# Four-layer graph network over sorted edges using segmented vector scans

A Trainium2 kernel in raw Bass, and a series of changes to it. Each change is traced through the code, then its result is given.

Edges are handled in batches of 512 (`BE`), 208 batches in all, and each layer's edge phase pipelines them over `SLOTS = 4` slots with `pipeline`, which calls each stage at its own lag. In `edges_attention` the sync queue loads seeds and masks, gpsimd gathers key and value rows, and the tensor engine transposes them into PSUM and forms head scores. The vector engine spreads the query, finds a running maximum, and scans the softmax numerator `num` and denominator `den` along each destination's edges, carrying the last column of a batch into the next through `start`. The scalar engine computes `prob` with `exps` and stores the transposed sums. The engines are ordered by semaphores, most of which rise once per batch, while those of the DMAs rise by 16 per transfer and are kept per slot: `need(sem, n)` waits for n + 1, and `room(sem, n, depth)` waits for n - depth + 1.

## The inputs

The reference program's inputs, by name, type and shape:

~~~text
x: float32 [6250, 128]
src: int32 [106250]
dst: int32 [106250]
edge_weight: float32 [106250]
L0_gnn_weight: float32 [256, 128]
L1_gnn_W1: float32 [257, 128]
L1_gnn_b1: float32 [128]
L1_gnn_W2: float32 [128, 128]
L1_gnn_b2: float32 [128]
L1_gnn_U1: float32 [256, 128]
L1_gnn_c1: float32 [128]
L1_gnn_U2: float32 [128, 128]
L1_gnn_c2: float32 [128]
L2_gnn_mlp_w1: float32 [256, 64]
L2_gnn_mlp_b1: float32 [64]
L2_gnn_mlp_w2: float32 [64, 1]
L2_gnn_mlp_b2: float32 [1]
L2_gnn_conv_w: float32 [128, 128]
L2_gnn_conv_b: float32 [128]
L3_gnn_Wq: float32 [128, 128]
L3_gnn_bq: float32 [128]
L3_gnn_Wk: float32 [128, 128]
L3_gnn_bk: float32 [128]
L3_gnn_Wv: float32 [128, 128]
L3_gnn_bv: float32 [128]
L3_gnn_Wskip: float32 [128, 128]
L3_gnn_bskip: float32 [128]
L3_gnn_Wbeta: float32 [384, 1]
~~~

## The kernel

This version passes the check below. Parts that the changes do not touch are left out, as marked.

~~~python
from contextlib import ExitStack
import numpy as np
import concourse.bass as bass
from concourse import mybir
F32 = mybir.dt.float32
I32 = mybir.dt.int32
BF16 = mybir.dt.bfloat16
ALU = mybir.AluOpType
ACT = mybir.ActivationFunctionType
AX = mybir.AxisListType.X
P = 128
N, E, D = 6250, 106250, 128
HID = 64
HEADS, HEAD = 4, 32
BT = 4
BE = BT * P
SLOTS = 4
TILES = -(-E // (P * BT * SLOTS)) * BT * SLOTS
BATCHES = TILES // BT
EP = TILES * P
NT = -(-N // (P * BT)) * BT
NP = NT * P
NB = NT // BT
NSLOTS = 3
FAR = -3.0e38
EPS = 1e-5
W3 = D + HEADS
def need(eng, sem, n):
    eng.wait_ge(sem, n + 1)
def room(eng, sem, n, depth):
    if isinstance(n, int) and n < depth:
        return
    eng.wait_ge(sem, n - depth + 1)
def landed(eng, sems, k, r, dmas=1):
    eng.wait_ge(sems[k], 16 * dmas * (r + 1))
# ... lines 36 to 39 left out
def pipeline(eng, count, slots, stages):
    lag_max = max(lag for lag, _ in stages)
    head = -(-(lag_max + slots) // slots)
    rounds = count // slots
    def step(r0, k0, peeled):
        for lag, f in stages:
            q = k0 - lag
            k, r = q % slots, r0 + q // slots
            n = r * slots + k
            if peeled and not 0 <= n < count:
                continue
            f(n, k, r)
    for s in range(min(head, rounds) * slots):
        step(s // slots, s % slots, True)
    if rounds > head:
        with eng.Fori(head, rounds) as i:
            for k0 in range(slots):
                step(i, k0, False)
    for s in range(max(rounds, 0) * slots, count + lag_max):
        step(s // slots, s % slots, True)
class Phase:
    def __init__(self, nc, name):
        self.nc, self.name, self.sems, self.ctx = nc, name, [], ExitStack()
    def __enter__(self):
        return self
    def sb(self, name, shape, dtype=F32):
        return self.ctx.enter_context(self.nc.sbuf_tensor(f"{self.name}_{name}", shape, dtype))
    def ps(self, name, shape=(P, BE), dtype=F32):
        return self.ctx.enter_context(self.nc.psum_tensor(f"{self.name}_{name}", list(shape), dtype))
    def sem(self, name):
        s = self.nc.alloc_semaphore(name=f"{self.name}_{name}")
# ... lines 71 to 90 left out
def rows(tile):
    return tile.rearrange("p a b -> p (a b)")
def cols(t):
    return slice(t * P, (t + 1) * P)
def build(nc, d, out):
    with ExitStack() as ctx:
        def sb(name, shape, dtype=F32):
            return ctx.enter_context(nc.sbuf_tensor(name, shape, dtype))
        def dram(name, shape, dtype=F32):
            return nc.dram_tensor(name, shape, dtype, kind="Internal").ap()
# ... lines 101 to 122 left out
        g["w"], g["row"], g["wide"] = weights, rowsb, wide
        g["same"] = dram("same", [EP], BF16)
        g["fresh"] = dram("fresh", [EP], BF16)
        g["ends"] = dram("ends", [EP], BF16)
# ... lines 127 to 148 left out
def setup(nc, d, g):
# ... lines 150 to 175 left out
    with Phase(nc, "set") as ph:
# ... lines 177 to 199 left out
        def _(sp):
# ... lines 201 to 209 left out
            sp.wait_ge(s_mask, 1)
            sp.dma_start(chunk(g["same"]), g["same_c"][:, :]).then_inc(s_w, 16)
            sp.wait_ge(s_mask, 2)
            sp.dma_start(chunk(g["fresh"]), far[0][:, :]).then_inc(s_w, 16)
# ... lines 214 to 222 left out
        def _(act):
            act.wait_ge(s_zero, 1)
            seed = g["seed"].rearrange("(p c t) f -> c p (t f)", p=P, t=16)
            for c in range(TILES // 16):
                act.dma_start(seed[c], zero[:, :]).then_inc(s_fill, 16)
            def copy(n, k, r):
                need(act, s_tp, n)
                act.activation(g["xT"][:, bass.ds(n * BE, BE)], pT[k][:, :], ACT.Copy).then_inc(s_tc, 1)
            pipeline(act, NB, NSLOTS, [(0, copy)])
            act.wait_ge(s_fill, 16 * (TILES // 16))
        @block.tensor
        def _(pe):
            pe.wait_ge(s_id, 2)
            def turn(n, k, r):
                landed(pe, s_xs, k, r)
                room(pe, s_tc, n, NSLOTS)
                for t in range(BT):
                    m = pe.transpose(pT[k][:, cols(t)], xs[k][:, t, :], g["ident"][:, :])
                m.then_inc(s_tp, 1)
            pipeline(pe, NB, NSLOTS, [(0, turn)])
        @block.gpsimd
        def _(gp):
            gp.memset(zero[:, :], 0.0).then_inc(s_zero, 1)
            gp.memset(g["ident"][:, :], 0.0).then_inc(s_id, 1)
            gp.wait_ge(s_id, 1)
            gp.affine_select(out=g["ident"][:, :], in_=g["ident"][:, :], compare_op=ALU.not_equal, fill=1.0, base=0,
                             pattern=[[-1, P]], channel_multiplier=1).then_inc(s_id, 1)
            gp.iota(ti[2][:, :], [[1, NT]], base=0, channel_multiplier=NT).then_inc(s_id, 1)
            gp.wait_ge(s_tiles, 1)
            def fetch(n, k, r):
                room(gp, s_cmp, n, NSLOTS)
                gp.tensor_copy(idx[k][:, :], tile_i[:, bass.ds(n * BT, BT)]).then_inc(s_ix, 1)
                need(gp, s_ix, n)
                gp.sem_inc(s_go, 1)
                for t in range(BT):
                    gp.indirect_dma_start(out=drow[k][:, t, :], out_offset=None, in_=d["dst_rows"],
                                          in_offset=bass.IndirectOffsetOnAxis(ap=idx[k][:, t:t + 1], axis=0)).then_inc(s_row[k], 16)
            pipeline(gp, NB, NSLOTS, [(0, fetch)])
# ... lines 261 to 318 left out
def gatherer(gp, table, gath, idx, s_gath, s_idx, s_go, s_free):
    def gather(n, k, r):
# ... lines 321 to 323 left out
        for t in range(BT):
            gp.indirect_dma_start(out=gath[k][:, t, :], out_offset=None, in_=table,
                                  in_offset=bass.IndirectOffsetOnAxis(ap=idx[k][:, t:t + 1], axis=0)).then_inc(s_gath[k], 16)
    pipeline(gp, BATCHES, SLOTS, [(0, gather)])
def indexer(v, g, idx, s_idx, s_gath):
    for k in range(SLOTS):
        v.tensor_copy(idx[k][:, :], g["src"][:, k * BT:(k + 1) * BT]).then_inc(s_idx, 1)
    def ahead(n, k, r):
        landed(v, s_gath, k, r, BT)
        v.tensor_copy(idx[k][:, :], g["src"][:, bass.ds((n + SLOTS) * BT, BT)]).then_inc(s_idx, 1)
    return ahead
def start_of(acc, n, k):
    return 0.0 if isinstance(n, int) and n == 0 else acc[(k - 1) % len(acc)][:, BE - 1:BE]
def edges_sum(nc, g, name, table, ew):
    with Phase(nc, name) as ph:
# ... lines 339 to 344 left out
        pB = [ph.ps(f"pB{k}") for k in range(2)]
        s_turn, s_scan, s_ret, s_back, s_scale = (ph.sem(n) for n in ("turn", "scan", "ret", "back", "scale"))
        s_mask, s_out = ph.slot_sems("mask", SLOTS), ph.slot_sems("out", SLOTS)
        run = g["run"].rearrange("(p t) f -> p t f", p=P)
# ... lines 349 to 351 left out
        def _(sp):
            def load(n, k, r):
                room(sp, s_scan, n, SLOTS)
                sp.dma_start(mask[k][:, :], g["same"][bass.ds(n * BE, BE)].unsqueeze(0).to_broadcast([P, BE])).then_inc(s_mask[k], 16)
            pipeline(sp, BATCHES, SLOTS, [(0, load)])
        @block.gpsimd
        def _(gp):
            gatherer(gp, table, gath, idx, s_gath, s_idx, s_go, s_free)
        @block.tensor
        def _(pe):
            def turn(n, k, r):
                if ew is None:
                    landed(pe, s_gath, k, r, BT)
                else:
                    need(pe, s_scale, n)
                room(pe, s_scan, n, 2)
                for t in range(BT):
                    rows_in = gath[k][:, t, :] if ew is None else scaled[k % 2][:, t, :]
                    m = pe.transpose(pT[k % 2][:, cols(t)], rows_in, g["ident"][:, :])
                m.then_inc(s_turn, 1)
            def ret(n, k, r):
                need(pe, s_scan, n)
                room(pe, s_back, n, 2)
                for t in range(BT):
                    m = pe.transpose(pB[k % 2][:, cols(t)], acc[k][:, cols(t)], g["ident"][:, :])
                m.then_inc(s_ret, 1)
            pipeline(pe, BATCHES, SLOTS, [(0, turn), (1, ret)])
        @block.vector
        def _(v):
            def scan(n, k, r):
                need(v, s_turn, n)
                landed(v, s_mask, k, r)
                room(v, s_ret, n, SLOTS)
                room(v, s_scan, n, 1)
                v.tensor_tensor_scan(acc[k][:, :], mask[k][:, :], pT[k % 2][:, :], start_of(acc, n, k),
                                     ALU.mult, ALU.add).then_inc(s_scan, 1)
            pipeline(v, BATCHES, SLOTS, [(0, scan), (0, indexer(v, g, idx, s_idx, s_gath))])
        @block.scalar
        def _(act):
            def scale(n, k, r):
                landed(act, s_gath, k, r, BT)
                room(act, s_turn, n, 2)
                for t in range(BT):
                    a = act.activation(scaled[k % 2][:, t, :], gath[k][:, t, :], ACT.Copy, scale=ew[:, bass.ds(n * BT + t, 1)])
                a.then_inc(s_scale, 1)
            def store(n, k, r):
                need(act, s_ret, n)
                stored(act, s_out, k, r)
                act.activation(rows(back[k][:, :, :]), pB[k % 2][:, :], ACT.Copy).then_inc(s_back, 1)
                need(act, s_back, n)
                act.dma_start(run[:, bass.ds(n * BT, BT), :], back[k][:, :, :]).then_inc(s_out[k], 16)
            pipeline(act, BATCHES, SLOTS, ([] if ew is None else [(0, scale)]) + [(2, store)])
            for k in range(SLOTS):
                act.wait_ge(s_out[k], 16 * BATCHES // SLOTS)
def mask_load(sp, table, mask, s_mask, s_free):
    def load(n, k, r):
        room(sp, s_free, n, SLOTS)
        sp.dma_start(mask[k][:, :], table[bass.ds(n * BE, BE)].unsqueeze(0).to_broadcast([P, BE])).then_inc(s_mask[k], 16)
    return load
def edges_max(nc, d, g):
    w = g["w"]
    with Phase(nc, "L1") as ph:
        gath, idx, s_gath, s_idx, s_go = edge_buffers(ph, D)
        slot = lambda name, width=BE, dtype=F32: [ph.sb(f"{name}{k}", [P, width], dtype) for k in range(SLOTS)]
        weight = ph.sb("weight", [P, TILES])
        same, fresh = slot("same", BE, BF16), slot("fresh", BE, BF16)
        seed, sent, dest, pre, hid, acc, back = (slot(n) for n in ("seed", "sent", "dest", "pre", "hid", "acc", "back"))
        pA = [ph.ps(f"pA{k}") for k in range(2)]
# ... lines 420 to 422 left out
        s_wt, s_sent, s_turn, s_turns, s_dest, s_pre, s_hid, s_msg, s_max, s_ret, s_back = (ph.sem(n) for n in
            ("wt", "sent", "turn", "turns", "dest", "pre", "hid", "msg", "max", "ret", "back"))
        s_same, s_fresh, s_seed, s_out = (ph.slot_sems(n, SLOTS) for n in ("same", "fresh", "seed", "out"))
        run = g["run"].rearrange("(p t) f -> p t f", p=P)
        seeds = g["seed"].rearrange("(p t) f -> p t f", p=P)
        block = ph.block()
        @block.sync
        def _(sp):
            sp.dma_start(weight[:, :], d["weight"]).then_inc(s_wt, 16)
            def load_seed(n, k, r):
                room(sp, s_turns, n, SLOTS)
                sp.dma_start(seed[k][:, :].rearrange("p (t f) -> p t f", t=BT), seeds[:, bass.ds(n * BT, BT), :]).then_inc(s_seed[k], 16)
            pipeline(sp, BATCHES, SLOTS, [(0, load_seed), (0, mask_load(sp, g["same"], same, s_same, s_dest)),
                                          (0, mask_load(sp, g["fresh"], fresh, s_fresh, s_max))])
        @block.gpsimd
        def _(gp):
            gatherer(gp, g["tab"], gath, idx, s_gath, s_idx, s_go, s_sent)
        @block.tensor
        def _(pe):
            def turn_seed(n, k, r):
                landed(pe, s_seed, k, r)
                room(pe, s_dest, n, 2)
                for t in range(BT):
                    m = pe.transpose(pS[k % 2][:, cols(t)], seed[k][:, cols(t)], g["ident"][:, :])
                m.then_inc(s_turns, 1)
            def turn(n, k, r):
                need(pe, s_sent, n)
                room(pe, s_pre, n, 2)
                for t in range(BT):
                    m = pe.transpose(pA[k % 2][:, cols(t)], sent[k][:, cols(t)], g["ident"][:, :])
                m.then_inc(s_turn, 1)
            def message(n, k, r):
                need(pe, s_hid, n)
                room(pe, s_max, n, 2)
                pe.matmul(pM[k % 2][:, :], w["W2"][:, :], hid[k][:, :], start=True, stop=True).then_inc(s_msg, 1)
            def ret(n, k, r):
                need(pe, s_max, n)
                room(pe, s_back, n, 2)
                for t in range(BT):
                    m = pe.transpose(pB[k % 2][:, cols(t)], acc[k][:, cols(t)], g["ident"][:, :])
                m.then_inc(s_ret, 1)
            pipeline(pe, BATCHES, SLOTS, [(0, turn_seed), (0, turn), (1, message), (2, ret)])
        @block.vector
        def _(v):
            def add_weight(n, k, r):
# ... lines 468 to 472 left out
                a.then_inc(s_sent, 1)
            def spread(n, k, r):
                need(v, s_turns, n)
                landed(v, s_same, k, r)
                room(v, s_dest, n, 1)
                room(v, s_pre, n, SLOTS)
                v.tensor_tensor_scan(dest[k][:, :], same[k][:, :], pS[k % 2][:, :], start_of(dest, n, k), ALU.mult, ALU.add).then_inc(s_dest, 1)
            def add_dest(n, k, r):
                need(v, s_turn, n)
# ... lines 482 to 490 left out
            v.wait_ge(s_wt, 16)
            ahead = indexer(v, g, idx, s_idx, s_gath)
            pipeline(v, BATCHES, SLOTS, [(0, add_weight), (0, ahead), (0, spread), (0, add_dest), (2, top)])
        @block.scalar
        def _(act):
            def relu(n, k, r):
                need(act, s_pre, n)
                room(act, s_msg, n, SLOTS)
                act.activation(hid[k][:, :], pre[k][:, :], ACT.Relu).then_inc(s_hid, 1)
            def store(n, k, r):
                need(act, s_ret, n)
                stored(act, s_out, k, r)
                act.activation(back[k][:, :], pB[k % 2][:, :], ACT.Copy).then_inc(s_back, 1)
                need(act, s_back, n)
                act.dma_start(run[:, bass.ds(n * BT, BT), :], back[k][:, :].rearrange("p (t f) -> p t f", t=BT)).then_inc(s_out[k], 16)
            pipeline(act, BATCHES, SLOTS, [(0, relu), (3, store)])
            for k in range(SLOTS):
                act.wait_ge(s_out[k], 16 * BATCHES // SLOTS)
def edges_gate(nc, g, z):
    w = g["w"]
    H = slice(0, HID)
    with Phase(nc, "L2a") as ph:
        gath, idx, s_gath, s_idx, s_go = edge_buffers(ph, HID)
        slot = lambda name, width=BE, dtype=F32, p=HID: [ph.sb(f"{name}{k}", [p, width], dtype) for k in range(SLOTS)]
        same, seed = slot("same", BE, BF16), slot("seed", BT * HID, F32, P)
        dest, pre, hid = (slot(n) for n in ("dest", "pre", "hid"))
        pA = [ph.ps(f"pA{k}") for k in range(2)]
        pS = [ph.ps(f"pS{k}") for k in range(2)]
        pZ = [ph.ps(f"pZ{k}") for k in range(2)]
        s_turn, s_turns, s_dest, s_pre, s_hid, s_dot, s_z, s_tgo = (ph.sem(n) for n in
            ("turn", "turns", "dest", "pre", "hid", "dot", "z", "tgo"))
        s_same, s_seed = (ph.slot_sems(n, SLOTS) for n in ("same", "seed"))
        seeds = g["seed"].rearrange("(p t) f -> p t f", p=P)
        block = ph.block()
        @block.sync
        def _(sp):
            def load_seed(n, k, r):
                room(sp, s_turns, n, SLOTS)
                sp.dma_start(seed[k][:, :].rearrange("p (t f) -> p t f", t=BT), seeds[:, bass.ds(n * BT, BT), 0:HID]).then_inc(s_seed[k], 16)
            def load_same(n, k, r):
                room(sp, s_dest, n, SLOTS)
                sp.dma_start(same[k][:, :], g["same"][bass.ds(n * BE, BE)].unsqueeze(0).to_broadcast([HID, BE])).then_inc(s_same[k], 16)
            pipeline(sp, BATCHES, SLOTS, [(0, load_seed), (0, load_same)])
        @block.gpsimd
        def _(gp):
            gatherer(gp, g["tab_h"], gath, idx, s_gath, s_idx, s_go, s_turn)
        @block.tensor
        def _(pe):
            def turn(n, k, r):
                landed(pe, s_seed, k, r)
                room(pe, s_dest, n, 2)
                pe.sem_inc(s_tgo, 1)
                for t in range(BT):
                    m = pe.transpose(pS[k % 2][H, cols(t)], seed[k][:, t * HID:(t + 1) * HID], g["ident"][:, :])
                m.then_inc(s_turns, 1)
                landed(pe, s_gath, k, r, BT)
                room(pe, s_pre, n, 2)
                pe.sem_inc(s_tgo, 1)
                for t in range(BT):
                    m = pe.transpose(pA[k % 2][H, cols(t)], gath[k][:, t, :], g["ident"][:, :])
                m.then_inc(s_turn, 1)
            def dot(n, k, r):
                need(pe, s_hid, n)
                room(pe, s_z, n, 2)
                for t in range(BT):
                    m = pe.matmul(pZ[k % 2][:, t:t + 1], hid[k][:, cols(t)], w["M2"][:, :], start=True, stop=True)
                m.then_inc(s_dot, 1)
            pipeline(pe, BATCHES, SLOTS, [(0, turn), (2, dot)])
        @block.vector
        def _(v):
            def spread(n, k, r):
                need(v, s_turns, n)
                landed(v, s_same, k, r)
                room(v, s_dest, n, 1)
                room(v, s_pre, n, SLOTS)
                v.tensor_tensor_scan(dest[k][:, :], same[k][:, :], pS[k % 2][H, :], start_of(dest, n, k), ALU.mult, ALU.add).then_inc(s_dest, 1)
            def add_dest(n, k, r):
                need(v, s_turn, n)
                need(v, s_dest, n)
                room(v, s_hid, n, SLOTS)
                v.tensor_tensor(pre[k][:, :], pA[k % 2][H, :], dest[k][:, :], ALU.add).then_inc(s_pre, 1)
            def keep(n, k, r):
                need(v, s_dot, n)
                v.tensor_copy(z[:, bass.ds(n * BT, BT)], pZ[k % 2][:, 0:BT]).then_inc(s_z, 1)
            ahead = indexer(v, g, idx, s_idx, s_gath)
            pipeline(v, BATCHES, SLOTS, [(0, spread), (0, add_dest), (0, ahead), (3, keep)])
        @block.scalar
        def _(act):
            def gelu(n, k, r):
                need(act, s_pre, n)
                room(act, s_dot, n, SLOTS)
                act.activation(hid[k][:, :], pre[k][:, :], ACT.Gelu).then_inc(s_hid, 1)
            pipeline(act, BATCHES, SLOTS, [(0, gelu)])
def degrees(nc, g, ew):
    with Phase(nc, "deg") as ph:
# ... lines 586 to 605 left out
        def _(act):
            act.activation(ew[:, :], ew[:, :], ACT.Sigmoid, bias=g["wide"]["m2"][:, 0:1]).then_inc(s_sig, 1)
            for j in range(wide_t):
                width = min(P, TILES - j * P)
                need(act, s_t, j)
                if j >= 2:
                    act.wait_ge(s_ld[j % 2], 16 * (j // 2))
                act.activation(lin[j % 2][0:width, :], pT[j % 2][0:width, 0:P], ACT.Copy).then_inc(s_lin, 1)
                need(act, s_lin, j)
                act.dma_start(g["ew"].rearrange("(t l) a -> t (l a)", l=P)[j * P:j * P + width, :], lin[j % 2][0:width, :]).then_inc(s_ld[j % 2], 16)
            for k in range(2):
                act.wait_ge(s_ld[k], 16 * len(range(k, wide_t, 2)))
            act.dma_start(c[:, :], g["ew"].rearrange("(p i) a -> p (i a)", p=P)).then_inc(s_c, 16)
            act.wait_ge(s_run, 1)
            act.dma_start(g["ew"].rearrange("(p i) a -> p (i a)", p=P), run[:, :]).then_inc(s_c, 16)
            act.wait_ge(s_c, 32)
            act.sem_inc(s_run, 1)
            act.wait_ge(s_deg, 1)
            act.activation(deg[:, :], deg[:, :], ACT.Sqrt).then_inc(s_deg, 1)
        @block.tensor
        def _(pe):
            pe.wait_ge(s_sig, 1)
            for j in range(wide_t):
                width = min(P, TILES - j * P)
                room(pe, s_lin, j, 2)
                pe.transpose(pT[j % 2][0:width, 0:P], ew[:, j * P:j * P + width], g["ident"][:, :]).then_inc(s_t, 1)
            pe.wait_ge(s_v, 2)
            pe.transpose(pE[0:1, 0:P], run[:, TILES - 1:TILES], g["ident"][:, :])
            pe.transpose(pE[0:1, P:2 * P], open_[:, TILES - 1:TILES], g["ident"][:, :]).then_inc(s_pe, 1)
            pe.wait_ge(s_v, 5)
            pe.matmul(pC[:, 0:1], carry[0:1, 0:P], g["ones"][0:1, 0:1], start=True, stop=True).then_inc(s_pe, 1)
        @block.vector
        def _(v):
            link = Chain(v, s_v)
            v.wait_ge(s_c, 16)
            link(v.tensor_tensor_scan(run[:, :], g["same_c"][:, :], c[:, :], 0.0, ALU.mult, ALU.add))
            link(v.tensor_tensor_scan(open_[:, :], g["same_c"][:, :], g["same_c"][:, :], 1.0, ALU.mult, ALU.min))
            v.wait_ge(s_pe, 1)
            link(v.memset(carry[:, :], 0.0))
            link(v.tensor_copy(ends[:, :, :].rearrange("a b c -> a (b c)"), pE[0:1, 0:2 * P]))
            link(v.tensor_tensor_scan(carry[0:1, 1:P + 1], ends[0:1, 1, :], ends[0:1, 0, :], 0.0, ALU.mult, ALU.add))
            v.wait_ge(s_pe, 2)
            link(v.tensor_copy(cin[:, :], pC[:, 0:1]))
            v.scalar_tensor_tensor(run[:, :], open_[:, :], cin[:, 0:1], run[:, :], ALU.mult, ALU.add).then_inc(s_run, 1)
            def keep(n, k, r):
                landed(v, s_gath, k, r, BT)
                v.tensor_copy(deg[:, bass.ds(n * BT, BT)], got[k][:, :]).then_inc(s_got, 1)
            pipeline(v, NB, NSLOTS, [(0, keep)])
            v.wait_ge(s_got, NB)
            link(v.tensor_tensor(deg[:, :], deg[:, :], g["has"][:, :], ALU.mult))
            v.tensor_scalar(deg[:, :], deg[:, :], 1.0, None, ALU.add).then_inc(s_deg, 1)
            v.wait_ge(s_deg, 2)
            link(v.reciprocal(g["dinv"][:, :], deg[:, :]))
            def scale(n, k, r):
                stored(v, s_out, k, r)
                v.tensor_tensor(xs[k][:, :, :], g["xt"][:, bass.ds(n * BT, BT), :],
                                g["dinv"][:, bass.ds(n * BT, BT)].unsqueeze(2).to_broadcast([P, BT, D]), ALU.mult).then_inc(s_xs, 1)
            pipeline(v, NB, NSLOTS, [(0, scale)])
        @block.gpsimd
        def _(gp):
            gp.wait_ge(s_run, 2)
            def fetch(n, k, r):
                room(gp, s_got, n, NSLOTS)
                gp.tensor_copy(idx[k][:, :], g["last_e"][:, bass.ds(n * BT, BT)]).then_inc(s_ix, 1)
                need(gp, s_ix, n)
                gp.sem_inc(s_go, 1)
                for t in range(BT):
                    gp.indirect_dma_start(out=got[k][:, t:t + 1], out_offset=None, in_=g["ew"],
                                          in_offset=bass.IndirectOffsetOnAxis(ap=idx[k][:, t:t + 1], axis=0)).then_inc(s_gath[k], 16)
            pipeline(gp, NB, NSLOTS, [(0, fetch)])
        @block.sync
        def _(sp):
            tab = g["tab"].rearrange("(p t) f -> p t f", p=P)
            def store(n, k, r):
                need(sp, s_xs, n)
                sp.dma_start(tab[:, bass.ds(n * BT, BT), :], xs[k][:, :, :]).then_inc(s_out[k], 16)
            pipeline(sp, NB, NSLOTS, [(0, store)])
            for k in range(NSLOTS):
                sp.wait_ge(s_out[k], 16 * len(range(k, NB, NSLOTS)))
def edges_attention(nc, g):
    with Phase(nc, "L3") as ph:
        gath, idx, s_gath, s_idx, s_go = edge_buffers(ph, 2 * D)
        slot = lambda name, width=BE, dtype=F32, c=2: [ph.sb(f"{name}{k}", [P, width], dtype) for k in range(c)]
        same, fresh, ends = (slot(n, BE, BF16, SLOTS) for n in ("same", "fresh", "ends"))
        seed = slot("seed", BE, F32, SLOTS)
        dest, prod, top, ref, diff, prob, pv, num, den = (slot(n, w, F32, c) for n, w, c in (
            ("dest", BE, 2), ("prod", BE, 2), ("top", BE, 2), ("ref", BE, 2), ("diff", BE + 1, 2), ("prob", BE + 1, 2),
            ("pv", BE, 1), ("num", BE, 2), ("den", BE, 2)))
        pv = pv[0]
        start, zero = slot("start", 2, F32, 1)[0], slot("zero", 1, F32, 1)[0]
        back = [ph.sb(f"back{k}", [P, BT, W3]) for k in range(SLOTS)]
        blocks = ph.sb("blocks", [P, P])
        pS, pK, pB, pD = (ph.ps(n) for n in ("pS", "pK", "pB", "pD"))
        pV = [ph.ps(f"pV{k}") for k in range(2)]
        pC = [ph.ps(f"pC{k}") for k in range(2)]
        (s_c, s_cc, s_turns, s_turnk, s_turnv, s_dest, s_prod, s_score, s_top, s_ref, s_diff, s_prob, s_pv, s_init, s_num, s_den,
         s_ret, s_back, s_col) = (ph.sem(n) for n in ("c", "cc", "turns", "turnk", "turnv", "dest", "prod", "score", "top", "ref",
                                      "diff", "prob", "pv", "init", "num", "den", "ret", "back", "col"))
        s_same, s_fresh, s_ends, s_seed, s_out = (ph.slot_sems(n, SLOTS) for n in ("same", "fresh", "ends", "seed", "out"))
        run = g["run3"].rearrange("(p t) f -> p t f", p=P)
        seeds = g["seed"].rearrange("(p t) f -> p t f", p=P)
        block = ph.block()
        @block.sync
        def _(sp):
            def load_seed(n, k, r):
                room(sp, s_turns, n, SLOTS)
                sp.dma_start(seed[k][:, :].rearrange("p (t f) -> p t f", t=BT), seeds[:, bass.ds(n * BT, BT), :]).then_inc(s_seed[k], 16)
            pipeline(sp, BATCHES, SLOTS, [(0, load_seed), (0, mask_load(sp, g["same"], same, s_same, s_num)),
                                          (0, mask_load(sp, g["fresh"], fresh, s_fresh, s_top)),
                                          (0, mask_load(sp, g["ends"], ends, s_ends, s_ref))])
        @block.gpsimd
        def _(gp):
            gatherer(gp, g["tab_kv"], gath, idx, s_gath, s_idx, s_go, s_turnv)
        @block.tensor
        def _(pe):
            def turn(n, k, r):
                landed(pe, s_seed, k, r)
                room(pe, s_dest, n, 1)
                for t in range(BT):
                    m = pe.transpose(pS[:, cols(t)], seed[k][:, cols(t)], g["ident"][:, :])
                m.then_inc(s_turns, 1)
                landed(pe, s_gath, k, r, BT)
                room(pe, s_prod, n, 1)
                for t in range(BT):
                    m = pe.transpose(pK[:, cols(t)], gath[k][:, t, 0:D], g["ident"][:, :])
                m.then_inc(s_turnk, 1)
            def turn_values(n, k, r):
                room(pe, s_pv, n, 2)
                for t in range(BT):
                    m = pe.transpose(pV[k % 2][:, cols(t)], gath[k][:, t, D:2 * D], g["ident"][:, :])
                m.then_inc(s_turnv, 1)
            def score(n, k, r):
                need(pe, s_prod, n)
                room(pe, s_diff, n, 2)
                pe.matmul(pC[k % 2][:, :], blocks[:, :], prod[k % 2][:, :], start=True, stop=True).then_inc(s_score, 1)
            def ret(n, k, r):
                need(pe, s_num, n)
                need(pe, s_den, n)
                room(pe, s_back, n, 1)
                for t in range(BT):
                    pe.transpose(pB[:, cols(t)], num[k % 2][:, cols(t)], g["ident"][:, :])
                for t in range(BT):
                    m = pe.transpose(pD[:, cols(t)], den[k % 2][:, cols(t)], g["ident"][:, :])
                m.then_inc(s_ret, 1)
            pe.wait_ge(s_cc, HEADS)
            pipeline(pe, BATCHES, SLOTS, [(0, turn), (0, score), (1, turn_values), (3, ret)])
        @block.vector
        def _(v):
            v.memset(blocks[:, :], 0.0).then_inc(s_c, 1)
            v.memset(zero[:, :], 0.0).then_inc(s_c, 1)
            v.wait_ge(s_c, 2)
            for h in range(HEADS):
                part = slice(h * HEAD, (h + 1) * HEAD)
                v.memset(blocks[part, part], float(HEAD) ** -0.5).then_inc(s_cc, 1)
            def spread(n, k, r):
                need(v, s_turns, n)
                landed(v, s_same, k, r)
                room(v, s_dest, n, 1)
                room(v, s_prod, n, 2)
                v.tensor_tensor_scan(dest[k % 2][:, :], same[k][:, :], pS[:, :], start_of(dest, n, k % 2), ALU.mult, ALU.add).then_inc(s_dest, 1)
            def query(n, k, r):
                need(v, s_turnk, n)
                need(v, s_dest, n)
                room(v, s_score, n, 2)
                v.tensor_tensor(prod[k % 2][:, :], pK[:, :], dest[k % 2][:, :], ALU.mult).then_inc(s_prod, 1)
            def peak(n, k, r):
                need(v, s_score, n)
                landed(v, s_fresh, k, r)
                room(v, s_top, n, 1)
                room(v, s_ref, n, 2)
                v.tensor_tensor_scan(top[k % 2][:, :], fresh[k][:, :], pC[k % 2][:, :], start_of(top, n, k % 2), ALU.add, ALU.max).then_inc(s_top, 1)
            def reference(n, k, r):
                landed(v, s_ends, k, r)
                need(v, s_top, n)
                room(v, s_diff, n, 1)
                v.tensor_tensor_scan(ref[k % 2][:, ::-1], ends[k][:, ::-1], top[k % 2][:, ::-1], FAR, ALU.add, ALU.max).then_inc(s_ref, 1)
            def distance(n, k, r):
                need(v, s_ref, n)
                room(v, s_prob, n, 2)
                v.tensor_tensor(diff[k % 2][:, 0:BE], pC[k % 2][:, :], ref[k % 2][:, :], ALU.subtract).then_inc(s_diff, 1)
            def step_back(n, k, r):
                need(v, s_ref, n)
                room(v, s_prob, n, 2)
                if isinstance(n, int) and n == 0:
                    v.memset(diff[k % 2][:, BE:BE + 1], 0.0).then_inc(s_col, 1)
                else:
                    v.scalar_tensor_tensor(diff[k % 2][:, BE:BE + 1], ref[(k - 1) % 2][:, BE - 1:BE], ref[k % 2][:, 0:1], zero[:, :],
                                           ALU.subtract, ALU.min).then_inc(s_col, 1)
            def weigh(n, k, r):
                need(v, s_prob, n)
                need(v, s_turnv, n)
                room(v, s_num, n, 1)
                v.tensor_tensor(pv[:, :], pV[k % 2][:, :], prob[k % 2][:, 0:BE], ALU.mult).then_inc(s_pv, 1)
            def rescale(n, k, r):
                need(v, s_prob, n)
                room(v, s_num, n, 1)
                if isinstance(n, int) and n == 0:
                    v.memset(start[:, :], 0.0).then_inc(s_init, 1)
                else:
                    v.tensor_tensor(start[:, 0:1], num[(k - 1) % 2][:, BE - 1:BE], prob[k % 2][:, BE:BE + 1], ALU.mult)
                    v.tensor_tensor(start[:, 1:2], den[(k - 1) % 2][:, BE - 1:BE], prob[k % 2][:, BE:BE + 1], ALU.mult).then_inc(s_init, 1)
            def total(n, k, r):
                landed(v, s_same, k, r)
                need(v, s_init, n)
                room(v, s_ret, n, 2)
                v.tensor_tensor_scan(den[k % 2][:, :], same[k][:, :], prob[k % 2][:, 0:BE], start[:, 1:2], ALU.mult, ALU.add).then_inc(s_den, 1)
                need(v, s_pv, n)
                v.tensor_tensor_scan(num[k % 2][:, :], same[k][:, :], pv[:, :], start[:, 0:1], ALU.mult, ALU.add).then_inc(s_num, 1)
            ahead = indexer(v, g, idx, s_idx, s_gath)
            pipeline(v, BATCHES, SLOTS, [(1, peak), (0, spread), (1, reference), (0, query), (0, ahead), (1, step_back), (1, distance),
                                         (2, rescale), (2, weigh), (2, total)])
        @block.scalar
        def _(act):
            def exps(n, k, r):
                need(act, s_diff, n)
                need(act, s_col, n)
                room(act, s_den, n, 2)
                act.activation(prob[k % 2][:, :], diff[k % 2][:, :], ACT.Exp).then_inc(s_prob, 1)
            def store(n, k, r):
                need(act, s_ret, n)
                stored(act, s_out, k, r)
                act.activation(back[k][:, :, 0:D], pB[:, :].rearrange("p (t f) -> p t f", t=BT), ACT.Copy)
                act.activation(back[k][:, :, D:W3], pD[:, 0:BE:HEAD].rearrange("p (t h) -> p t h", t=BT), ACT.Copy).then_inc(s_back, 1)
                need(act, s_back, n)
                act.dma_start(run[:, bass.ds(n * BT, BT), :], back[k][:, :, :]).then_inc(s_out[k], 16)
            pipeline(act, BATCHES, SLOTS, [(0, exps), (2, store)])
            for k in range(SLOTS):
                act.wait_ge(s_out[k], 16 * BATCHES // SLOTS)
def nodes(nc, g, layer, out):
    w, row, wide = g["w"], g["row"], g["wide"]
    width = W3 if layer == 3 else D
    table = g["run3"] if layer == 3 else g["run"]
    nxt = [("W1s", None, g["tab"]), ("M1s", None, g["tab_h"]), ("Wkv", "bkv", g["tab_kv"]), None][layer]
    seed_w = [("W1d", "b1"), ("M1d", "m1"), ("Wq", "bq"), None][layer]
    last_layer = layer == 3
    tw = w[nxt[0]].shape[1] if nxt else 0
    sw = w[seed_w[0]].shape[1] if nxt else 0
    with Phase(nc, f"N{layer}") as ph:
        slot = lambda name, shape, dtype=F32: [ph.sb(f"{name}{k}", shape, dtype) for k in range(NSLOTS)]
        idx = slot("idx", [P, BT], I32)
        got = ph.sb("got", [P, NT, width])
        agg, y, xn = (slot(n, [P, BT, D]) for n in ("agg", "y", "xn"))
        xT = slot("xT", [P, BE]) if layer != 2 else None
        aT = slot("aT", [P, BE]) if layer in (0, 1) else None
        uT = slot("uT", [P, BE]) if layer == 1 else None
        if not last_layer:
            idf, xn_T, seed, tab = slot("idf", [P, BT], I32), slot("xnT", [P, BE]), slot("seed", [P, BT, D]), slot("tab", [P, BT, tw])
        sq = ph.sb("sq", [P, BT, D])
        minus, var, inv, std = (ph.sb(n, [P, BT]) for n in ("minus", "var", "inv", "std"))
        if layer >= 2:
            part = ph.sb("part", [P, BT, D])
        if last_layer:
            part2 = ph.sb("part2", [P, BT, D])
            dot, beta = ph.sb("dot", [P, BT]), ph.sb("beta", [P, BT])
            inv_den = ph.sb("inv_den", [P, BT, HEADS])
            w_out, w_skip = ph.sb("w_out", [P, D]), ph.sb("w_skip", [P, D])
        pA, pU, pY, pX, pQ = (ph.ps(n) for n in ("pA", "pU", "pY", "pX", "pQ"))
        pT = [ph.ps(f"pT{j}") for j in range(2)]
        (s_ix, s_if, s_go, s_gz, s_agg, s_turn, s_aT, s_xs, s_u, s_uT, s_y, s_dot, s_beta, s_sum, s_bias, s_var, s_std, s_inv, s_xn,
         s_turnx, s_xnT, s_keep, s_tab, s_tabc, s_seedc, s_prep, s_norm, s_att, s_mix, s_zero, s_pre, s_ago) = (ph.sem(n) for n in (
            "ix", "if", "go", "gz", "agg", "turn", "aT", "xs", "u", "uT", "y", "dot", "beta", "sum", "bias", "var", "std", "inv", "xn",
            "turnx", "xnT", "keep", "tab", "tabc", "seedc", "prep", "norm", "att", "mix", "zero", "pre", "ago"))
        s_got, s_scat, s_tout = (ph.slot_sems(n, NSLOTS) for n in ("got", "scat", "tout"))
        block = ph.block()
        over = lambda a, n, m=D: a.unsqueeze(2).to_broadcast([P, n, m])
        tiled = lambda a: a.unsqueeze(1).to_broadcast([P, BT, D])
        now = lambda a, n: a[:, bass.ds(n * BT, BT)]
        now3 = lambda a, n: a[:, bass.ds(n * BT, BT), :]
        per_slot = lambda k: len(range(k, NB, NSLOTS))
        @block.gpsimd
        def _(gp):
            if not last_layer and sw < D:
                for k in range(NSLOTS):
                    gp.memset(seed[k][:, :, :], 0.0).then_inc(s_zero, 1)
            def fetch(n, k, r):
                stored(gp, s_got, k, r, BT)
                gp.tensor_copy(idx[k][:, :], now(g["last"], n)).then_inc(s_ix, 1)
                need(gp, s_ix, n)
                gp.sem_inc(s_go, 1)
                for t in range(BT):
                    gp.indirect_dma_start(out=got[:, n * BT + t, :], out_offset=None, in_=table,
                                          in_offset=bass.IndirectOffsetOnAxis(ap=idx[k][:, t:t + 1], axis=0)).then_inc(s_got[k], 16)
            def scatter(n, k, r):
                stored(gp, s_scat, k, r, BT)
                gp.tensor_copy(idf[k][:, :], now(g["first"], n)).then_inc(s_if, 1)
                need(gp, s_if, n)
                need(gp, s_seedc, n)
                gp.sem_inc(s_gz, 1)
                for t in range(BT):
                    gp.indirect_dma_start(out=g["seed"], out_offset=bass.IndirectOffsetOnAxis(ap=idf[k][:, t:t + 1], axis=0),
                                          in_=seed[k][:, t, :], in_offset=None, bounds_check=EP - 1, oob_is_err=False).then_inc(s_scat[k], 16)
            for n in range(NB):
                fetch(n, n % NSLOTS, n // NSLOTS)
            if not last_layer:
                pipeline(gp, NB, NSLOTS, [(0, scatter)])
                for k in range(NSLOTS):
                    gp.wait_ge(s_scat[k], 16 * BT * per_slot(k))
        @block.sync
        def _(sp):
            if last_layer:
                full, rest = N // NT, N % NT
                def store(n, k, r):
                    need(sp, s_xn, n)
                    sp.dma_start(now3(out[0:full * NT, :].rearrange("(p t) f -> p t f", t=NT), n), xn[k][0:full, :, :]).then_inc(s_tout[k], 16)
                pipeline(sp, NB, NSLOTS, [(0, store)])
                for k in range(NSLOTS):
                    sp.wait_ge(s_tout[k], 16 * per_slot(k))
                need(sp, s_keep, NB - 1)
                sp.dma_start(out[full * NT:N, :].unsqueeze(0), g["x"][full:full + 1, 0:rest, :]).then_inc(s_tout[0], 16)
                sp.wait_ge(s_tout[0], 16 * (per_slot(0) + 1))
            else:
                to = nxt[2].rearrange("(p t) f -> p t f", p=P)
                def store(n, k, r):
                    need(sp, s_tabc, n)
                    sp.dma_start(now3(to, n), tab[k][:, :, :]).then_inc(s_tout[k], 16)
                pipeline(sp, NB, NSLOTS, [(0, store)])
                for k in range(NSLOTS):
                    sp.wait_ge(s_tout[k], 16 * per_slot(k))
# ... lines 924 to 1117 left out
_WEIGHTS = ["L0_gnn_weight", "L1_gnn_W1", "L1_gnn_b1", "L1_gnn_W2", "L1_gnn_b2", "L1_gnn_U1", "L1_gnn_c1", "L1_gnn_U2", "L1_gnn_c2",
            "L2_gnn_mlp_w1", "L2_gnn_mlp_b1", "L2_gnn_mlp_w2", "L2_gnn_mlp_b2", "L2_gnn_conv_w", "L2_gnn_conv_b",
            "L3_gnn_Wq", "L3_gnn_bq", "L3_gnn_Wk", "L3_gnn_bk", "L3_gnn_Wv", "L3_gnn_bv", "L3_gnn_Wskip", "L3_gnn_bskip", "L3_gnn_Wbeta"]
def kernel(**inputs):
# ... lines 1122 to 1146 left out
    d = {n: nc.dram_tensor("in_" + n, a.shape, _mybir.dt.from_np(a.dtype), kind="ExternalInput").ap() for n, a in arrays.items()}
    out = nc.dram_tensor("out_0", (N, D), F32, kind="ExternalOutput").ap()
# ... lines 1149 to 1152 left out
~~~

## The check

Each version is built for the chip and then run in the instruction-level simulator with its race detector on. The run must end, and the outputs must be finite and agree with the reference within bounds. A version can fail by a data race (a PSUM bank conflict among them), a semaphore race, a deadlock, NaN or inf, wrong values, a read of memory that it has not written, or a refusal by the build. The simulator fills memory that was never written with NaN and refuses most reads of bytes that still belong to an earlier tile.

## Change 1, to the kernel above

~~~diff
--- before.py
+++ after.py
@@ -710,7 +710,7 @@
             def load_seed(n, k, r):
                 room(sp, s_turns, n, SLOTS)
                 sp.dma_start(seed[k][:, :].rearrange("p (t f) -> p t f", t=BT), seeds[:, bass.ds(n * BT, BT), :]).then_inc(s_seed[k], 16)
-            pipeline(sp, BATCHES, SLOTS, [(0, load_seed), (0, mask_load(sp, g["same"], same, s_same, s_num)),
+            pipeline(sp, BATCHES, SLOTS, [(0, load_seed), (0, mask_load(sp, g["same"], same, s_same, s_den)),
                                           (0, mask_load(sp, g["fresh"], fresh, s_fresh, s_top)),
                                           (0, mask_load(sp, g["ends"], ends, s_ends, s_ref))])
         @block.gpsimd
@@ -729,7 +729,6 @@
                 for t in range(BT):
                     m = pe.transpose(pK[:, cols(t)], gath[k][:, t, 0:D], g["ident"][:, :])
                 m.then_inc(s_turnk, 1)
-            def turn_values(n, k, r):
                 room(pe, s_pv, n, 2)
                 for t in range(BT):
                     m = pe.transpose(pV[k % 2][:, cols(t)], gath[k][:, t, D:2 * D], g["ident"][:, :])
@@ -748,7 +747,7 @@
                     m = pe.transpose(pD[:, cols(t)], den[k % 2][:, cols(t)], g["ident"][:, :])
                 m.then_inc(s_ret, 1)
             pe.wait_ge(s_cc, HEADS)
-            pipeline(pe, BATCHES, SLOTS, [(0, turn), (0, score), (1, turn_values), (3, ret)])
+            pipeline(pe, BATCHES, SLOTS, [(0, turn), (0, score), (2, ret)])
         @block.vector
         def _(v):
             v.memset(blocks[:, :], 0.0).then_inc(s_c, 1)
@@ -797,7 +796,6 @@
                 room(v, s_num, n, 1)
                 v.tensor_tensor(pv[:, :], pV[k % 2][:, :], prob[k % 2][:, 0:BE], ALU.mult).then_inc(s_pv, 1)
             def rescale(n, k, r):
-                need(v, s_prob, n)
                 room(v, s_num, n, 1)
                 if isinstance(n, int) and n == 0:
                     v.memset(start[:, :], 0.0).then_inc(s_init, 1)
@@ -807,13 +805,13 @@
             def total(n, k, r):
                 landed(v, s_same, k, r)
                 need(v, s_init, n)
+                need(v, s_pv, n)
                 room(v, s_ret, n, 2)
+                v.tensor_tensor_scan(num[k % 2][:, :], same[k][:, :], pv[:, :], start[:, 0:1], ALU.mult, ALU.add).then_inc(s_num, 1)
                 v.tensor_tensor_scan(den[k % 2][:, :], same[k][:, :], prob[k % 2][:, 0:BE], start[:, 1:2], ALU.mult, ALU.add).then_inc(s_den, 1)
-                need(v, s_pv, n)
-                v.tensor_tensor_scan(num[k % 2][:, :], same[k][:, :], pv[:, :], start[:, 0:1], ALU.mult, ALU.add).then_inc(s_num, 1)
             ahead = indexer(v, g, idx, s_idx, s_gath)
-            pipeline(v, BATCHES, SLOTS, [(1, peak), (0, spread), (1, reference), (0, query), (0, ahead), (1, step_back), (1, distance),
-                                         (2, rescale), (2, weigh), (2, total)])
+            pipeline(v, BATCHES, SLOTS, [(0, spread), (1, weigh), (0, query), (1, rescale), (1, total), (0, peak), (0, ahead), (0, reference),
+                                         (0, step_back), (0, distance)])
         @block.scalar
         def _(act):
             def exps(n, k, r):
~~~

The change moves the value transposes into `turn`, shortens the lags of `ret` and of the softmax stages, issues the `num` scan before `den`, frees `same` on `s_den`, and drops the `s_prob` wait from `rescale`. Two things are to be checked: whether `rescale` reaches `prob` only after `s_prob` covers its batch, and whether both scans of the previous batch have finished before `rescale` reads `den` and overwrites `start`.

Within one vector step the list now has `(1, weigh), (0, query), (1, rescale), (1, total)`, so `weigh` and `rescale` meet the same batch n, `weigh` first. `weigh` opens with `need(v, s_prob, n)`, a wait for `s_prob` >= n + 1. `exps` posts that count from the activation that writes all 513 columns of `prob[k % 2]`, so column 512 is written when `rescale` reads it.

`total` issues the `num` scan and then the `den` scan. `room(v, s_num, n, 1)` in `rescale` covers `num` of batch n - 1 but not the `den` scan behind it. Between that `total` and `rescale` of batch n stand `peak` and `reference` of batch n, and `reference` has `need(v, s_top, n)`, which `peak` posts. The Trainium skill's PSUM page gives VectorE a strict FIFO queue, so `peak` finishing means the earlier `den` scan finished. Both last columns are final and both readers of `start` are done.

The mask slot is released by `den`, now its last reader. `room(pe, s_pv, n, 2)` in `turn` needs `weigh` of batch n - 2, fed by `turn` and `score` of earlier steps.

Verdict: it passes the check.

Result: the version passed the check.

## Change 2, on top of change 1

~~~diff
--- before.py
+++ after.py
@@ -796,7 +796,7 @@
                 room(v, s_num, n, 1)
                 v.tensor_tensor(pv[:, :], pV[k % 2][:, :], prob[k % 2][:, 0:BE], ALU.mult).then_inc(s_pv, 1)
             def rescale(n, k, r):
-                room(v, s_num, n, 1)
+                room(v, s_den, n, 1)
                 if isinstance(n, int) and n == 0:
                     v.memset(start[:, :], 0.0).then_inc(s_init, 1)
                 else:
~~~

The change makes `rescale` wait for the previous batch on `s_den` in place of `s_num`. Two things are to be checked: whether the previous batch's `num` and `den` scans are both complete before `rescale` reads their last columns and overwrites `start`, and whether an earlier wait in the vector queue covers the column of `prob` that `rescale` reads.

In the version it starts from, `total` issues the `num` scan first and the `den` scan second, each posting its own semaphore once per batch. `room(v, s_den, n, 1)` waits for `s_den` >= n, the increment of `den` for batch n - 1. The Trainium skill's PSUM page describes VectorE's queue as strict FIFO, so `num` of that batch, issued just before, is complete too. Column 511 of `num[(k - 1) % 2]` and of `den[(k - 1) % 2]` is final, and both scans have consumed `start[:, 0:1]` and `start[:, 1:2]`. For n = 0 `room` returns at once, and the memset of `start` has no earlier reader.

The list runs `(1, weigh)` before `(1, rescale)` at equal lag, and `weigh` waits with `need(v, s_prob, n)` for n + 1 increments. `exps` posts each one from the activation that writes all 513 columns, so `prob[k % 2][:, BE:BE + 1]` is ready.

The new wait closes no circle: `den` of batch n - 1 is issued one vector step before `rescale` of batch n.

Verdict: it passes the check.

Result: the version passed the check.

## Change 3, to the kernel above

~~~diff
--- before.py
+++ after.py
@@ -710,7 +710,7 @@
             def load_seed(n, k, r):
                 room(sp, s_turns, n, SLOTS)
                 sp.dma_start(seed[k][:, :].rearrange("p (t f) -> p t f", t=BT), seeds[:, bass.ds(n * BT, BT), :]).then_inc(s_seed[k], 16)
-            pipeline(sp, BATCHES, SLOTS, [(0, load_seed), (0, mask_load(sp, g["same"], same, s_same, s_num)),
+            pipeline(sp, BATCHES, SLOTS, [(0, load_seed), (0, mask_load(sp, g["same"], same, s_same, s_den)),
                                           (0, mask_load(sp, g["fresh"], fresh, s_fresh, s_top)),
                                           (0, mask_load(sp, g["ends"], ends, s_ends, s_ref))])
         @block.gpsimd
~~~

The change makes the load of the `same` mask in `edges_attention` wait on `s_den` where it waited on `s_num`. Two things are to be checked: whether `spread` has finished with a slot of `same` by the time `s_den` counts that batch, and whether every scan in `total` that reads the slot has finished by that same count.

`spread` of batch n reads `same[k]` and posts `s_dest`. `query` of the same batch waits with `need(v, s_dest, n)`, and `total` of that batch comes two steps later in the vector stream. By the time `s_den` counts the batch, the read by `spread` is over.

`total` reads the slot twice. The `den` scan reads `same[k][:, :]` and posts `s_den`; after it come `need(v, s_pv, n)` and the `num` scan, which reads the same 512 columns and posts `s_num`. The increment of `s_den` therefore belongs to the first of the two readers and says nothing of the second.

Slot 0 shows the overlap. The load of batch 4 waits in `room(sp, s_free, n, SLOTS)` for 4 - 4 + 1 = 1, and `s_free` is now `s_den`. `den` of batch 0 makes it 1. The only other wait in front of this load, in `load_seed`, is on `s_turns`. The DMA may then write `same[0]` while `num` of batch 0 is still reading it, so its sums can take batch 4's mask.

Verdict: it fails with a data race.

Result: the version failed with a data race.

~~~text
RaceCondition: Single-core race (core 0)
WRITE(L3_same0) without proper synchronization with prior op READ(L3_same0) which is DVE instruction #3951, but this WRITE is only synchronized with DVE instructions through #3950. The current op is SDMA packets on HWDGE queue of SP (qSPDynamicHW) engines 0,1,2,3,4,5,6,7,8,9,10,11,12,13,14,15 (#1582 on engine 0).
Prior Instruction I-9795 : DVE TensorScalarPtr wait:S[L3_pv]>=1 out=[dt.float32@L3_num0_set:[[512, 128], [1, 512]]] in=[dt.bfloat16@L3_same0_set:[[512, 128], [1, 512]], dt.float32@L3_start0_set:[[2, 128], [1, 1]], dt.float32@L3_pv0_set:[[512, 128], [1, 512]]] op0=AluOpType.mult reverse0=False op1=AluOpType.add reverse1=False apply_transpose=False is_tensor_scalar_addr=False is_scalar_tensor_tensor=True is_tensor_tensor_scan=True negate_second_output=False  update:S[L3_num]++1
[cut]
~~~

## Change 4, on top of change 2

~~~diff
--- before.py
+++ after.py
@@ -710,7 +710,7 @@
             def load_seed(n, k, r):
                 room(sp, s_turns, n, SLOTS)
                 sp.dma_start(seed[k][:, :].rearrange("p (t f) -> p t f", t=BT), seeds[:, bass.ds(n * BT, BT), :]).then_inc(s_seed[k], 16)
-            pipeline(sp, BATCHES, SLOTS, [(0, load_seed), (0, mask_load(sp, g["same"], same, s_same, s_den)),
+            pipeline(sp, BATCHES, SLOTS, [(0, load_seed), (0, mask_load(sp, g["same"], same, s_same, s_num)),
                                           (0, mask_load(sp, g["fresh"], fresh, s_fresh, s_top)),
                                           (0, mask_load(sp, g["ends"], ends, s_ends, s_ref))])
         @block.gpsimd
~~~

The change makes the load of the `same` mask in `edges_attention` wait on `s_num` where it waited on `s_den`. Two things are to be checked: whether the increment of `s_num` for a batch comes after the last read of that slot of `same` in `total`, and whether the read of the slot by `spread` is complete by then.

In the version it starts from, `total` issues the `num` scan with `.then_inc(s_num, 1)` and, directly behind it, the `den` scan with `.then_inc(s_den, 1)`. Both read all 512 columns of `same[k]`. The increment of `s_num` is attached to the first reader, and the second still has the slot to read when it is posted.

For slot 0, the load of batch 4 waits in `room(sp, s_free, n, SLOTS)` for 4 - 4 + 1 = 1. With `s_free` bound to `s_num`, the end of `num` of batch 0 supplies that 1. The sync stream's other wait before this load is `room(sp, s_turns, n, SLOTS)` in `load_seed`, which concerns the seed transposes. Nothing makes the DMA wait for `den` of batch 0.

`spread` is no obstacle: `query` waits with `need(v, s_dest, n)` for it, one step before `total` of that batch is issued. The `den` scan alone is exposed. The DMA can overwrite `same[0]` while that scan reads it, mixing two batches' masks in the denominator.

Verdict: it fails with a data race.

Result: the version failed with a data race.

~~~text
RaceCondition: Single-core race (core 0)
WRITE(L3_same0) without proper synchronization with prior op READ(L3_same0) which is DVE instruction #3943, but this WRITE is only synchronized with DVE instructions through #3942. The current op is SDMA packets on HWDGE queue of SP (qSPDynamicHW) engines 0,1,2,3,4,5,6,7,8,9,10,11,12,13,14,15 (#1582 on engine 0).
Prior Instruction I-9767 : DVE TensorScalarPtr out=[dt.float32@L3_den0_set:[[512, 128], [1, 512]]] in=[dt.bfloat16@L3_same0_set:[[512, 128], [1, 512]], dt.float32@L3_start0_set+1:[[2, 128], [1, 1]], dt.float32@L3_prob0_set:[[513, 128], [1, 512]]] op0=AluOpType.mult reverse0=False op1=AluOpType.add reverse1=False apply_transpose=False is_tensor_scalar_addr=False is_scalar_tensor_tensor=True is_tensor_tensor_scan=True negate_second_output=False  update:S[L3_den]++1
[cut]
~~~

## Change 5, to the kernel above

~~~diff
--- before.py
+++ after.py
@@ -729,7 +729,6 @@
                 for t in range(BT):
                     m = pe.transpose(pK[:, cols(t)], gath[k][:, t, 0:D], g["ident"][:, :])
                 m.then_inc(s_turnk, 1)
-            def turn_values(n, k, r):
                 room(pe, s_pv, n, 2)
                 for t in range(BT):
                     m = pe.transpose(pV[k % 2][:, cols(t)], gath[k][:, t, D:2 * D], g["ident"][:, :])
@@ -748,7 +747,7 @@
                     m = pe.transpose(pD[:, cols(t)], den[k % 2][:, cols(t)], g["ident"][:, :])
                 m.then_inc(s_ret, 1)
             pe.wait_ge(s_cc, HEADS)
-            pipeline(pe, BATCHES, SLOTS, [(0, turn), (0, score), (1, turn_values), (3, ret)])
+            pipeline(pe, BATCHES, SLOTS, [(0, turn), (0, score), (2, ret)])
         @block.vector
         def _(v):
             v.memset(blocks[:, :], 0.0).then_inc(s_c, 1)
@@ -797,7 +796,6 @@
                 room(v, s_num, n, 1)
                 v.tensor_tensor(pv[:, :], pV[k % 2][:, :], prob[k % 2][:, 0:BE], ALU.mult).then_inc(s_pv, 1)
             def rescale(n, k, r):
-                need(v, s_prob, n)
                 room(v, s_num, n, 1)
                 if isinstance(n, int) and n == 0:
                     v.memset(start[:, :], 0.0).then_inc(s_init, 1)
~~~

The change appends the value transposes to `turn`, runs `ret` at lag two, and removes the wait on `s_prob` from `rescale`. Two things are to be checked: whether the wait on `s_pv` inside `turn` can always be met by vector work that needs nothing queued behind it on the tensor engine, and whether `prob` is known to be written for a batch when `rescale` reads it.

In `turn` of batch n, `room(pe, s_pv, n, 2)` asks for `s_pv` >= n - 1, which `weigh` of batch n - 2 posts in vector step n. The vector stages before it in that step need `s_turns` and `s_turnk` of batch n, both posted by transposes issued ahead of the wait, and `score` of batch n - 1 from the previous tensor step. `weigh` itself needs `s_turnv` of batch n - 2. Nothing it needs is queued behind the wait, so it can be met.

The vector list still has `(2, rescale), (2, weigh)`. `rescale` of batch 1, in step 3, reads `prob[1][:, 512:513]`, whose write raises `s_prob` to 2. Before it, `weigh` of batch 0 waits for 1, and `step_back` and `distance` of batch 2 wait for 2 - 2 + 1 = 1. The first wait for 2 is in `weigh` of batch 1, behind `rescale`.

The tensor engine adds no order here: `ret` of batch 0 skips its `s_back` wait, since `room` returns for n = 0. `room(v, s_num, n, 1)` covers batch 0 only. `rescale` can read column 512 before `exps` has written it.

Verdict: it fails with a data race.

Result: the version failed with a data race.

~~~text
RaceCondition: Single-core race (core 0)
READ(L3_prob1) without proper synchronization with prior op WRITE(L3_prob1) which is Activation instruction #2906, but this READ is only synchronized with Activation instructions through #2905.
Prior Instruction I-10260 : ACT Activation wait:S[L3_col]>=2 out=[dt.float32@L3_prob1_set:[[513, 128], [1, 513]]] in=[dt.float32@L3_diff1_set:[[513, 128], [1, 513]], 0, 1, 0] func=ActivationFunctionType.Exp  update:S[L3_prob]++1
Current Instruction I-9820 : DVE TensorTensor wait:S[L3_num]>=1 out=[dt.float32@L3_start0_set:[[2, 128], [1, 1]]] in=[dt.float32@L3_num0_set+511:[[512, 128], [1, 1]], dt.float32@L3_prob1_set+512:[[513, 128], [1, 1]]] op=AluOpType.mult 
~~~
